# A change to a kernel

A Trainium2 kernel in raw Bass for eight cores. Each change is traced through the code before it is run; then its result is given, and at the end why.

## The inputs

From the reference program:

~~~python
kernel_name = 'mk_conv_preact_d2_conv_nchw256_b1e158'
_drawn_inputs = setup_inputs
def setup_inputs(seed: int = 0):
    np.random.seed(seed)
    _w = jnp.asarray
    def _rec_inputs():
        import jax
        import jax.numpy as jnp
        _gk = jax.random.key(seed)
        x = -0.000125 + 0.9999 * jax.random.normal(jax.random.fold_in(_gk, 1), (8, 256, 128, 128), jnp.float32)
        return x
    x = _rec_inputs()
    def _L0_conv_setup():
        import jax, jax.numpy as jnp
        import numpy as np
        HEADS = 4
        DIM_HEAD = 32
        EPS = 1e-05
        key = jax.random.key(seed)
        ks = jax.random.split(key, 4)
        B, dim, H, W = (8, 256, 128, 128)
        hidden = HEADS * DIM_HEAD
        x = jax.random.normal(ks[0], (B, dim, H, W), dtype=jnp.float32)
        qkv_w = jax.random.normal(ks[1], (3 * hidden, dim), dtype=jnp.float32) * (1.0 / np.sqrt(dim))
        conv_w = jax.random.normal(ks[2], (dim, hidden), dtype=jnp.float32) * (1.0 / np.sqrt(hidden))
        conv_b = jax.random.normal(ks[3], (dim,), dtype=jnp.float32) * 0.01
        gamma = jnp.ones((dim,), dtype=jnp.float32)
        beta = jnp.zeros((dim,), dtype=jnp.float32)
        return {'x': x, 'qkv_w': qkv_w, 'conv_w': conv_w, 'conv_b': conv_b, 'gamma': gamma, 'beta': beta}
    _L0_conv_all = _L0_conv_setup()
    _L0_conv_in = {k: v for k, v in _L0_conv_all.items() if k in ('qkv_w', 'conv_w', 'conv_b', 'gamma', 'beta', )}
    del _L0_conv_all
    def _L1_conv_setup():
        import jax, jax.numpy as jnp
        import numpy as np
        key = jax.random.key(seed)
        k1, k2, k3, k4 = jax.random.split(key, 4)
        B, C, O, H, W = (32, 256, 256, 56, 56)
        HID = max(C // 16, 8)
        x = jax.random.normal(k1, (B, C, H, W), dtype=jnp.float32)
        w_conv = jax.random.normal(k2, (O, C, 1, 1), dtype=jnp.float32) / np.sqrt(C)
        w_se1 = jax.random.normal(k3, (HID, C), dtype=jnp.float32) / np.sqrt(C)
        w_se_out = jax.random.normal(k4, (O * C, HID), dtype=jnp.float32) / np.sqrt(HID)
        return {'x': x, 'w_conv': w_conv, 'w_se1': w_se1, 'w_se_out': w_se_out}
    _L1_conv_all = _L1_conv_setup()
    _L1_conv_in = {k: v for k, v in _L1_conv_all.items() if k in ('w_conv', 'w_se1', 'w_se_out', )}
    del _L1_conv_all
    return {
        "x": x,
        "L0_conv_qkv_w": _L0_conv_in["qkv_w"],
        "L0_conv_conv_w": _L0_conv_in["conv_w"],
        "L0_conv_conv_b": _L0_conv_in["conv_b"],
        "L0_conv_gamma": _L0_conv_in["gamma"],
        "L0_conv_beta": _L0_conv_in["beta"],
        "L1_conv_w_conv": _L1_conv_in["w_conv"],
        "L1_conv_w_se1": _L1_conv_in["w_se1"],
        "L1_conv_w_se_out": _L1_conv_in["w_se_out"],
    }
def setup_inputs(seed=0):
    import zlib
    import numpy as np
    out = dict(_drawn_inputs(seed))
    spreads = {'L0_conv_gamma': (1.0, 0.6), 'L0_conv_beta': (0.0, 0.1)}
    factors = {'L0_conv_qkv_w': 8.0, 'L0_conv_conv_w': 8.0, 'L0_conv_conv_b': 8.0}
    for name, (base, spread) in spreads.items():
        noise = np.random.default_rng([zlib.crc32(name.encode()), seed]).standard_normal(out[name].shape)
        drawn = base * np.exp(spread * noise) if base else spread * noise
        out[name] = jnp.asarray(drawn.astype(out[name].dtype))
    for name, factor in factors.items():
        out[name] = (out[name] * factor).astype(out[name].dtype)
    return out
~~~

## The kernel

This version passes the check below. Parts that the changes do not touch are left out, as marked.

~~~python
import concourse.bass as bass
from concourse import mybir
from contextlib import ExitStack
F32 = mybir.dt.float32
F32R = mybir.dt.float32r
ALU = mybir.AluOpType
ACT = mybir.ActivationFunctionType
AXX = mybir.AxisListType.X
P = 128
HEADS, DH = 4, 32
HID = HEADS * DH
GC = 8
T = 512
NT = T // P
EPS = 1e-5
BIG = 3.0e38
PARTS = ((0, 0), (0, 1), (1, 0))
TERMS_PE = 8
def block_program(nc, x, x_tok, qkv_t, conv_t, vecs_in, w1_t, se1_t, se_w, out):
    NCH = x.shape[0]
    NH = x.shape[2]
    N = NCH * T
    C = NH * P
    J = se1_t.shape[2]
    S1C = C + 2
    TERMS_DVE = J - TERMS_PE
    PAIRS = NCH // 2
    pieces = [(c, 2) for c in range(0, NCH - 8, 2)] + [(c, 1) for c in range(NCH - 8, NCH - 1)]
    q_dram = nc.dram_tensor("q_dram", (NCH, P, T), F32, kind="Internal").ap()
    se_dram = nc.dram_tensor("se_dram", (P, J, C), F32, kind="Internal").ap()
    ctx = ExitStack()
    with ctx:
        def sb(name, shape, dtype=F32):
            return ctx.enter_context(nc.sbuf_tensor(name, shape, dtype))
        def sem(name):
            return ctx.enter_context(nc.semaphore(name))
        x_sb = sb("x_sb", [P, NCH, NH, T])
# ... lines 38 to 43 left out
        WB = wT[:, :, 0:C]
        wqk = sb("wqk", [P, 2, NH, 2 * HID], F32R)
        MThl = wqk[:, :, :, :].rearrange("p s h o -> p (s h o)")[:, 0:2 * C].rearrange("p (s c) -> p s c", s=2)
# ... lines 47 to 50 left out
        work = sb("work", [P, 8 * T])
# ... lines 52 to 56 left out
        e_hl = sb("e_hl", [P, NT, 2, P], F32R)
        WS = e_hl[:, :, :, :].rearrange("p t s c -> p (t s c)").rearrange("p (s h o) -> p s h o", s=2, h=NH)
        xhl = sb("xhl", [P, 2, 2, NH, T], F32R)
        qhl = sb("qhl", [P, 2, 2 * T], F32R)
        qhl_tok = qhl[:, :, :].rearrange("p u (t s c) -> p u t s c", t=NT, s=2)
        x1_first = qhl[:, :, :].rearrange("p u n -> p (u n)").rearrange("p (s h n) -> p s h n", s=2, h=NH)
        xt = sb("xt", [P, 2, NT * C])
        xt_v = xt[:, :, :].rearrange("p u (t c) -> p u t c", t=NT)
        xt_hl = sb("xt_hl", [P, NT, S1C + C], F32R)
        ql = [xt[:, :, :].rearrange("p u c -> p (u c)")[:, n * T:(n + 1) * T] for n in range(4)]
        qm = sb("qm", [P, NT * HEADS])
        qsum = sb("qsum", [P, NT * HEADS])
        negk = sb("negk", [P, 1])
        negmax = sb("negmax", [P, 2])
        alpha = sb("alpha", [P, 2])
        acc = sb("acc", [P, S1C])
# ... lines 73 to 77 left out
        MT = sb("MT", [P, C])
# ... lines 79 to 89 left out
        qs = bn_rest[:, 0:NCH]
        qinv = bn_rest[:, NCH:NCH + 2 * NT * HEADS].rearrange("p (u a) -> p u a", u=2)
        hid = convT[:, 0:4 * J].rearrange("p (s j) -> p s j", s=4)
        se1R = convT[:, 4 * J:(4 + NH) * J].rearrange("p (h j) -> p h j", h=NH)
        sq = convT[:, (4 + NH) * J:(4 + NH) * J + NH * PAIRS].rearrange("p (h c) -> p h c", h=NH)
        xt_flat = xt_hl[:, :, :].rearrange("p t c -> p (t c)")
        q_parts = [WS[:, :, :, :].rearrange("p s h o -> p s (h o)")]
        q_parts += [qhl[:, u, :].rearrange("p (s n) -> p s n", s=2) for u in range(2)]
        q_parts += [xt_flat[:, 0:2 * T].rearrange("p (s n) -> p s n", s=2)]
        NQB = len(q_parts)
        scratch = xt_flat[:, 2 * T:4 * T].rearrange("p (c n) -> p c n", c=2)
        se_sb = [xhl[:, :, :, :, :].rearrange("p u s h n -> p (u s h n)").bitcast(F32).rearrange("p (j o) -> p j o", j=J),
                 work[:, :].rearrange("p (j o) -> p j o", j=J)]
        diag = [xt[:, :, :].rearrange("p u c -> p (u c)")[:, n * P:(n + 1) * P] for n in range(TERMS_PE)]
        PS = ctx.enter_context(nc.psum_tensor("PS", [P, 8, T], F32))
        ps_k = [PS[:, 0, :], PS[:, 7, :]]
        ps_qc, ps_qt, ps_eT, ps_qT = PS[:, 1, :], PS[:, 2, :], PS[:, 3, :], PS[:, 4, :]
        ps_S, ps_gram = PS[:, 5, 0:S1C], PS[:, 6, 0:2 * HID]
        ring = [PS[:, 0, :], PS[:, 7, :], PS[:, 1, :], PS[:, 2, :]]
        ps_sT, ps_ctx = [PS[:, 3, 0:P], PS[:, 2, 0:P]], PS[:, 3, C:C + P]
        ps_mt, ps_gm = PS[:, 5, 0:C], PS[:, 3, 0:C]
        ps_wb = [PS[:, 5, 0:C], PS[:, 6, 0:C]]
        ps_gmean, ps_gvar, ps_const = (PS[:, 4, n:n + NH] for n in (0, 8, 16))
        ps_hid = PS[:, 4, 32:32 + J]
        ps_ymean, ps_yvar = PS[:, 4, 64:64 + NH], PS[:, 4, 72:72 + NH]
# ... lines 115 to 118 left out
        se_bounced, se_in = sem("se_bounced"), [sem(f"se_in{h}") for h in range(NH)]
# ... lines 120 to 127 left out
        eT_ps, eh_ready, el_ready, S_ps, acc_done = (sem(n) for n in ("eT_ps", "eh_ready", "el_ready", "S_ps", "acc_done"))
        xth_ready, xtl_ready = sem("xth_ready"), sem("xtl_ready")
        qc_ps, qc_sb, qt_ps, q_shift = (sem(n) for n in ("qc_ps", "qc_sb", "qt_ps", "q_shift"))
        q_exp, q_inv, qn_ready, qh_ready, ql_ready = (sem(n) for n in ("q_exp", "q_inv", "qn_ready", "qh_ready", "ql_ready"))
        qT_ps, qT_sb, gram_ps = sem("qT_ps"), sem("qT_sb"), sem("gram_ps")
        q_st = [sem(f"q_st{u}") for u in range(2)]
        sT_ps, sT_act, sT_dve, ctx_ps, ctxm_ready, mt_ps = (
            sem(n) for n in ("sT_ps", "sT_act", "sT_dve", "ctx_ps", "ctxm_ready", "mt_ps"))
        mth_ready, mtl_ready, mt_ready = (sem(n) for n in ("mth_ready", "mtl_ready", "mt_ready"))
        gram_ready, mu_ready, gm_ps, ymean_ps, pz_ready, yvar_ps, yvar_ready, ydev_ready = (
            sem(n) for n in ("gram_ready", "mu_ready", "gm_ps", "ymean_ps", "pz_ready", "yvar_ps", "yvar_ready", "ydev_ready"))
        q_in = [sem(f"q_in{n}") for n in range(4)]
        mixh_dve, mixh_act, mixl_ready = sem("mixh_dve"), sem("mixh_act"), sem("mixl_ready")
        ring_full, ring_used, sq_done = sem("ring_full"), sem("ring_used"), sem("sq_done")
        mean1_ready, gmean1_ps, var1_ready, gvar1_ps, gvar1_ready, dev1_ready = (
            sem(n) for n in ("mean1_ready", "gmean1_ps", "var1_ready", "gvar1_ps", "gvar1_ready", "dev1_ready"))
        se1r_ready, hidden_ps, hidden_exp, hid_ready = (sem(n) for n in ("se1r_ready", "hidden_ps", "hidden_exp", "hid_ready"))
        diag_ready, wb_step, wb_ps, wb_ready, wsh_ready, ws_ready, const_ps = (
            sem(n) for n in ("diag_ready", "wb_step", "wb_ps", "wb_ready", "wsh_ready", "ws_ready", "const_ps"))
        x1h_ready, x1l_pool, x1l_dve, x1_used = (sem(n) for n in ("x1h_ready", "x1l_pool", "x1l_dve", "x1_used"))
        stored = sem("stored")
        SE_PIECES = 4
        SE_IN = 16 * SE_PIECES
        MIXED = NH * NCH
        block = ctx.enter_context(nc.Block())
        def mix_high_ready(engine, n):
            engine.wait_ge(q_in[n % 4], 16 * (n // 4 + 1))
            if n >= NQB:
                engine.wait_ge(ring_full, NH * (n - NQB + 1))
            elif n in (1, 2):
                engine.wait_ge(gram_ps, NCH - 2 + n)
            else:
                engine.wait_ge(S_ps, NCH)
        @block.sync
        def _(sp):
            for n, (c, size) in enumerate(pieces):
                sp.dma_start(x_sb[:, c:c + size, :, :].rearrange("p c h n -> p c (h n)"),
                             x[c:c + size].rearrange("c p h n -> p c (h n)")).then_inc(x_in[n], 16)
                if n == 1:
                    sp.dma_start(wT[:, :, :], qkv_t).then_inc(wqk_in, 16)
            for h in range(NH):
                sp.dma_start(x_sb[:, NCH - 1, h, :], x[NCH - 1, :, h, :]).then_inc(x_last[h], 16)
            def load_tokens(g):
                u = g % 2
                if g >= 2:
                    sp.wait_ge(xtl_ready, g - 1)
                sp.dma_start(xt_v[:, u, :, :], x_tok[g]).then_inc(xt_in[u], 16)
            def spill(g):
                sp.wait_ge(qT_sb, g + 1)
                sp.dma_start(q_dram[g], qT[:, g % 2, :]).then_inc(q_st[g % 2], 16)
            def load_queries(n):
                if n >= 4:
                    sp.wait_ge(mixl_ready, n - 3)
                sp.dma_start(ql[n % 4], q_dram[n]).then_inc(q_in[n % 4], 16)
            for g in range(2):
                load_tokens(g)
            sp.dma_start(convT[:, :], conv_t).then_inc(wc_in, 16)
            sp.dma_start(vecs[:, :, :], vecs_in).then_inc(vec_in, 16)
            sp.dma_start(w1T[:, :, :], w1_t).then_inc(w1_in, 16)
            sp.dma_start(se1T[:, :, :], se1_t).then_inc(se1_in, 16)
            sp.dma_start(se_dram, se_w[0]).then_inc(se_bounced, 16)
            for g in range(NCH):
                if g >= 1:
                    spill(g - 1)
                if g + 2 < NCH:
                    load_tokens(g + 2)
            for u in range(2):
                sp.wait_ge(q_st[u], 16 * (NCH // 2 - 1))
            sp.wait_ge(xtl_ready, NCH - 1)
            for n in range(2):
                load_queries(n)
            sp.wait_ge(xtl_ready, NCH)
            for n in range(2, 4):
                load_queries(n)
            spill(NCH - 1)
            for u in range(2):
                sp.wait_ge(q_st[u], 16 * (NCH // 2))
            sp.wait_ge(gram_ps, NCH)
            sp.wait_ge(se_bounced, 16)
            for n in range(4, NCH):
                load_queries(n)
                k, rest = divmod(n - 6, 3)
                if rest == 0 and 0 <= k < NH * SE_PIECES:
                    h, k = divmod(k, SE_PIECES)
                    js = slice(k * (J // SE_PIECES), (k + 1) * (J // SE_PIECES))
                    sp.dma_start(se_sb[h][:, js, :], (se_dram, se_w[1])[h][:, js, :]).then_inc(se_in[h], 16)
            for n in range(NCH):
                if n < NCH - 1:
                    sp.wait_ge(ring_used, MIXED + NH * (n + 1))
                    sp.dma_start(out[n], x_sb[:, n, :, :]).then_inc(stored, 16)
                else:
                    for h in range(NH):
                        sp.wait_ge(ring_used, MIXED + NH * n + h + 1)
                        sp.dma_start(out[n, :, h, :], x_sb[:, n, h, :]).then_inc(stored, 16)
            sp.wait_ge(stored, 16 * (NCH - 1 + NH))
        @block.gpsimd
        def _(pool):
            gp = nc.gpsimd
            steps = [0]
            def step(ins):
                steps[0] += 1
                ins.then_inc(pool_step, 1)
                pool.wait_ge(pool_step, steps[0])
            step(gp.memset(ident[:, :], 0.0))
            step(gp.affine_select(out=ident[:, :], in_=ident[:, :], compare_op=ALU.not_equal, fill=1.0,
# ... lines 233 to 242 left out
            pool.sem_inc(consts, 1)
            pool.wait_ge(xgvar_ready, 1)
            gp.tensor_tensor(RR, S1, powers[:, :], ALU.pow).then_inc(xdev_ready, 1)
            def low_tokens(g):
                pool.wait_ge(xth_ready, g + 1)
                gp.tensor_tensor(xt_hl[:, :, S1C:S1C + C], xt_v[:, g % 2, :, :], xt_hl[:, :, 0:C].bitcast(F32),
                                 ALU.subtract).then_inc(xtl_ready, 1)
            low_tokens(0)
            for g in range(NCH):
                u = g % 2
                pool.wait_ge(q_inv, g + 1)
                q4 = q_sb[:, u, :, :].rearrange("p (t e) d -> p t e d", e=HEADS)
                gp.tensor_tensor(q4, q4, qinv[:, u, :].rearrange("p (t e) -> p t e", e=HEADS)[:, :, :, None]
                                 .to_broadcast([P, NT, HEADS, DH]), ALU.mult).then_inc(qn_ready, 1)
                if g + 1 < NCH:
                    low_tokens(g + 1)
                if g == NCH - 1:
                    break
                pool.wait_ge(qh_ready, g + 1)
                gp.tensor_tensor(qhl_tok[:, u, :, 1, :], q_tok[:, u, :, :], qhl_tok[:, u, :, 0, :].bitcast(F32),
                                 ALU.subtract).then_inc(ql_ready, 1)
            def mix_low(n):
                pool.wait_ge((mixh_dve, mixh_act)[n % 2], n // 2 + 1)
                gp.tensor_tensor(q_parts[n % NQB][:, 1, :], ql[n % 4], q_parts[n % NQB][:, 0, :].bitcast(F32),
                                 ALU.subtract).then_inc(mixl_ready, 1)
            for n in range(2):
                mix_low(n)
            pool.wait_ge(yvar_ready, 1)
            gp.tensor_tensor(RS, VB, powers[:, :], ALU.pow).then_inc(ydev_ready, 1)
            for n in range(2, NCH):
                mix_low(n)
            def low(n, h):
                pool.wait_ge(x1h_ready, NH * n + h + 1)
                dst = x1_first if n == 0 else xhl[:, n % 2, :, :, :]
                gp.tensor_tensor(dst[:, 1, h, :], x_sb[:, n, h, :], dst[:, 0, h, :].bitcast(F32),
                                 ALU.subtract).then_inc(x1l_pool, 1)
            pool.wait_ge(gvar1_ready, 1)
            gp.tensor_tensor(R1, S1, powers[:, :], ALU.pow).then_inc(dev1_ready, 1)
            for h in range(NH):
                low(0, h)
# ... lines 283 to 285 left out
        def _(act):
# ... lines 287 to 291 left out
            def high(g):
                if g >= 2:
                    act.wait_ge(qc_ps, g - 1)
                sc.activation(xhl[:, g % 2, 0, :, :], x_sb[:, g, :, :], ACT.Copy).then_inc(xh_ready, 1)
            act.wait_ge(x_in[0], 16)
            for g in range(2):
                high(g)
            act.wait_ge(xdev_ready, 1)
            for w in (1, 0):
                cols = slice(w * HID, (w + 1) * HID)
                for h in range(NH):
                    sc.activation(wqk[:, 0, h, cols], wT[:, h, cols], ACT.Copy, scale=RR[:, h:h + 1]).then_inc(wh_ready, 1)
            def exp_k(g):
                u = g % 2
                act.wait_ge(negmax_ready, g + 1)
                if g >= 2:
                    act.wait_ge(eT_ps, g - 1)
                sc.activation(e_k[:, u, :], ps_k[u], ACT.Exp, bias=negmax[:, u:u + 1]).then_inc(ek_ready, 1)
                if g >= 2:
                    act.wait_ge(acc_done, g - 1)
                sc.activation(alpha[:, u:u + 1], negmax[:, 1 - u:2 - u], ACT.Exp, scale=-1.0,
                              bias=negmax[:, u:u + 1]).then_inc(alpha_ready, 1)
            def copy_eT(g):
                act.wait_ge(eT_ps, g + 1)
                if g >= 1:
                    act.wait_ge(S_ps, g)
                sc.activation(e_hl[:, :, 0, :], ps_eT.rearrange("p (t c) -> p t c", t=NT), ACT.Copy).then_inc(eh_ready, 1)
            def high_tokens(g):
                act.wait_ge(xt_in[g % 2], 16 * (g // 2 + 1))
                if g >= 1:
                    act.wait_ge(S_ps, g)
                sc.activation(xt_hl[:, :, 0:C], xt_v[:, g % 2, :, :], ACT.Copy).then_inc(xth_ready, 1)
            def copy_qc(g):
                act.wait_ge(qc_ps, g + 1)
                if g >= 2:
                    act.wait_ge(qt_ps, g - 1)
                sc.activation(qc[:, g % 2, :], ps_qc, ACT.Identity, bias=qbias[:, 0:1]).then_inc(qc_sb, 1)
            def exp_q(g):
                act.wait_ge(q_shift, g + 1)
                sc.activation(q_sb[:, g % 2, :, :], q_sb[:, g % 2, :, :], ACT.Exp).then_inc(q_exp, 1)
            def high_q(g):
                act.wait_ge(qn_ready, g + 1)
                if g >= 2:
                    act.wait_ge(gram_ps, g - 1)
                sc.activation(qhl_tok[:, g % 2, :, 0, :], q_tok[:, g % 2, :, :], ACT.Copy).then_inc(qh_ready, 1)
            def copy_qT(g):
                act.wait_ge(qT_ps, g + 1)
                if g >= 2:
                    act.wait_ge(q_st[g % 2], 16 * (g // 2))
                sc.activation(qT[:, g % 2, :], ps_qT, ACT.Copy, accum_out=qs[:, g:g + 1]).then_inc(qT_sb, 1)
            high_tokens(0)
            act.wait_ge(qbias_ps, 1)
            sc.activation(qbias[:, :], ps_qbias, ACT.Copy).then_inc(qbias_ready, 1)
            for g in range(NCH + 1):
                if g >= 1:
# ... lines 347 to 358 left out
                if 1 <= g < NCH:
                    high_tokens(g)
                if g + 2 < NCH:
                    high(g + 2)
            act.wait_ge(vbias_ps, 1)
            sc.activation(vbias[:, :], ps_vbias, ACT.Copy).then_inc(vbias_ready, 1)
            high_q(NCH - 1)
            copy_qT(NCH - 1)
            act.wait_ge(sT_ps, 1)
            sc.activation(sT[:, 0, :], ps_sT[0], ACT.Copy, scale=RR[:, 0:1]).then_inc(sT_act, 1)
            act.wait_ge(mt_ps, 1)
            sc.activation(MT[:, :], ps_mt, ACT.Copy).then_inc(mt_ready, 1)
            sc.activation(MThl[:, 0, :], ps_mt, ACT.Copy).then_inc(mth_ready, 1)
            def squares(n):
                for h in range(NH):
                    act.wait_ge(ring_used, NH * (2 * n + 1) + h + 1)
                    if n + h >= 1:
                        act.wait_ge(sq_done, NH * n + h)
                    sc.activation(scratch, x_sb[:, 2 * n:2 * n + 2, h, :], ACT.Square, bias=NB[:, h:h + 1],
                                  accum_out=sq[:, h, n:n + 1]).then_inc(sq_done, 1)
            def mix_high(n):
                if n < NCH:
                    mix_high_ready(act, n)
                    sc.activation(q_parts[n % NQB][:, 0, :], ql[n % 4], ACT.Copy).then_inc(mixh_act, 1)
            for n in range(1, NQB, 2):
                mix_high(n)
            for n in range(PAIRS):
                mix_high(NQB + 2 * n + 1)
                squares(n)
            act.wait_ge(ring_full, MIXED)
            for h in range(NH):
                sc.activation(x1_first[:, 0, h, :], x_sb[:, 0, h, :], ACT.Copy).then_inc(x1h_ready, 1)
            act.wait_ge(hidden_ps, 1)
            sc.activation(hid[:, 0, :], ps_hid, ACT.Exp, scale=-1.0).then_inc(hidden_exp, 1)
            act.wait_ge(hid_ready, 1)
            for n in range(TERMS_PE):
                j = TERMS_DVE + n
                sc.activation(diag[n], ident[:, :], ACT.Copy, scale=hid[:, 3, j:j + 1]).then_inc(diag_ready, 1)
            for h in range(NH):
                act.wait_ge(wb_ready, h + 1)
                sc.activation(WS[:, 0, h, :], WB[:, h, :], ACT.Copy, scale=R1[:, h:h + 1]).then_inc(wsh_ready, 1)
            for n in range(1, NCH):
                for h in range(NH):
                    if n >= 3:
                        if h == 0:
                            act.wait_ge(x1_used, n - 2)
                        else:
                            act.wait_ge(ring_full, MIXED + NH * (n - 1))
                    sc.activation(xhl[:, n % 2, 0, h, :], x_sb[:, n, h, :], ACT.Copy).then_inc(x1h_ready, 1)
        @block.tensor
        def _(pe):
# ... lines 410 to 412 left out
            def warm(n):
                for _ in range(n):
                    mm(ps_k[0][:, 0:P], ident[:, :], ident[:, :], start=True, stop=True)
            pe.wait_ge(x_in[-3], 16)
            warm(16)
            pe.wait_ge(xstat_ready, 1)
            mm(ps_gmean, group[:, :], mv[:, :, 0], start=True, stop=True).then_inc(xmean_ps, 1)
            pe.wait_ge(xvar_ready, 1)
            mm(ps_gvar, group[:, :], SVAR, start=True, stop=True).then_inc(xgvar_ps, 1)
            def project(dst, g, w):
                n = 0
                for h in range(NH):
                    if g == 0:
                        pe.wait_ge(wl_ready, NH * (1 - w) + h + 1)
                    for a, b in PARTS:
                        last = mm(dst, wqk[:, a, h, w * HID:(w + 1) * HID], xhl[:, g % 2, b, h, :],
                                  start=(n == 0), stop=(n == len(PARTS) * NH - 1))
                        n += 1
                return last
            def product_k(g):
                pe.wait_ge(xl_ready, g + 1)
                if g >= 2:
                    pe.wait_ge(ek_ready, g - 1)
                project(ps_k[g % 2], g, 1).then_inc(k_ps, 1)
            def product_q(g):
                if g >= 1:
                    pe.wait_ge(qc_sb, g)
                project(ps_qc, g, 0).then_inc(qc_ps, 1)
            def tokens_of(dst, src):
                for t in range(NT):
                    last = transpose(dst[:, t * P:(t + 1) * P], src[:, t * P:(t + 1) * P], ident[:, :])
                return last
            def transpose_k(g):
                pe.wait_ge(ek_ready, g + 1)
                if g >= 1:
                    pe.wait_ge(el_ready, g)
                tokens_of(ps_eT, e_k[:, g % 2, :]).then_inc(eT_ps, 1)
            def transpose_q(g):
                pe.wait_ge(qc_sb, g + 1)
                if g >= 1:
                    pe.wait_ge(q_shift, g)
                tokens_of(ps_qt, qc[:, g % 2, :]).then_inc(qt_ps, 1)
            def transpose_back(g):
                pe.wait_ge(qn_ready, g + 1)
                if g >= 1:
                    pe.wait_ge(qT_sb, g)
                for t in range(NT):
                    last = transpose(ps_qT[:, t * P:(t + 1) * P], q_tok[:, g % 2, t, :], ident[:, :])
                last.then_inc(qT_ps, 1)
            def product_S(g):
                pe.wait_ge(el_ready, g + 1)
                pe.wait_ge(xtl_ready, g + 1)
                if g >= 1:
                    pe.wait_ge(acc_done, g)
                for t in range(NT):
                    high, low = xt_hl[:, t, 0:S1C], xt_hl[:, t, S1C:S1C + C]
                    mm(ps_S, e_hl[:, t, 0, :], high, start=(t == 0), stop=False)
                    mm(ps_S[:, 0:C], e_hl[:, t, 0, :], low, start=False, stop=False)
                    last = mm(ps_S, e_hl[:, t, 1, :], high, start=False, stop=(t == NT - 1))
                last.then_inc(S_ps, 1)
            def gram_matrix(g):
                pe.wait_ge(ql_ready, g + 1)
                for t in range(NT):
                    last = mm(ps_gram, qhl_tok[:, g % 2, t, 0, :],
                              qhl_tok[:, g % 2, t, :, :].rearrange("p s c -> p (s c)"),
                              start=(g == 0 and t == 0), stop=(g == NCH - 1 and t == NT - 1))
                last.then_inc(gram_ps, 1)
# ... lines 480 to 525 left out
            pe.wait_ge(ctxm_ready, 1)
            mm(ps_mt, ctxm[:, :], convT[:, :], start=True, stop=True).then_inc(mt_ps, 1)
            def mixed(n):
                pe.wait_ge(mixl_ready, n + 1)
                for h in range(NH):
                    if n >= 2:
                        pe.wait_ge(ring_used, NH * (n - 2) + h + 1)
                    for m, (a, b) in enumerate(PARTS):
                        last = mm(ring[n % 2 * NH + h], MThl[:, a, h * P:(h + 1) * P], q_parts[n % NQB][:, b, :],
                                  start=(m == 0), stop=(m == len(PARTS) - 1))
                    last.then_inc(ring_full, 1)
            pe.wait_ge(qc_sb, NCH)
            pe.wait_ge(q_shift, NCH)
            warm(2)
            pe.wait_ge(mt_ready, 1)
            pe.wait_ge(gram_ready, 1)
            mm(ps_gm, gram_q[:, :], MT[:, :], start=True, stop=True).then_inc(gm_ps, 1)
            pe.wait_ge(mu_ready, 1)
            for h in range(NH):
                ins = mm(ps_ymean[:, h:h + 1], MT[:, h * P:(h + 1) * P], mu[:, 1:2], start=True, stop=True)
            ins.then_inc(ymean_ps, 1)
            pe.wait_ge(pz_ready, 1)
            for h in range(NH):
                ins = mm(ps_yvar[:, h:h + 1], pz[:, h * P:(h + 1) * P], ones[:, 0:1], start=True, stop=True)
            ins.then_inc(yvar_ps, 1)
            pe.wait_ge(mtl_ready, 1)
            for n in range(NCH):
                mixed(n)
            pe.wait_ge(ring_used, MIXED - 2)
            warm(8)
            pe.wait_ge(mean1_ready, 1)
            mm(ps_gmean, group[:, :], MEAN1, start=True, stop=True).then_inc(gmean1_ps, 1)
            warm(3)
            pe.wait_ge(var1_ready, 1)
            mm(ps_gvar, group[:, :], SVAR, start=True, stop=True).then_inc(gvar1_ps, 1)
            pe.wait_ge(w1_in, 16)
            warm(6)
# ... lines 563 to 569 left out
            for h in range(NH):
                pe.wait_ge(se_in[h], SE_IN)
                for n in range(TERMS_PE):
                    if h == 0:
# ... lines 574 to 576 left out
            for n in range(NCH):
                parts = x1_first if n == 0 else xhl[:, n % 2, :, :, :]
                for o in range(NH):
                    pe.wait_ge(ring_used, MIXED + NH * (n - 2) + o + 1)
                order = [(h, o) for h in range(NH) for o in range(NH)]
                if n == NCH - 1:
# ... lines 583 to 605 left out
        def _(dve):
            v_ = nc.vector
            def low(g):
                dve.wait_ge(xh_ready, g + 1)
                v_.tensor_tensor(xhl[:, g % 2, 1, :, :], x_sb[:, g, :, :], xhl[:, g % 2, 0, :, :].bitcast(F32),
                                 ALU.subtract).then_inc(xl_ready, 1)
# ... lines 612 to 648 left out
            def maximum_k(g):
                u = g % 2
                dve.wait_ge(k_ps, g + 1)
                v_.tensor_reduce(negk[:, :], ps_k[u], axis=AXX, op=ALU.max, negate=True)
                dve.drain()
                if g >= 1:
                    dve.wait_ge(alpha_ready, g)
                v_.tensor_tensor(negmax[:, u:u + 1], negmax[:, 1 - u:2 - u], negk[:, :], ALU.min)\
                  .then_inc(negmax_ready, 1)
            def shift_q(g):
                u = g % 2
                dve.wait_ge(qt_ps, g + 1)
                q4 = ps_qt.rearrange("p (t e d) -> p t e d", t=NT, d=DH)
                qm4 = qm[:, :].rearrange("p (t e) -> p t e", e=HEADS)
                v_.tensor_reduce(qm4, q4, axis=AXX, op=ALU.max)
                dve.drain()
                if g >= 2:
                    dve.wait_ge(qT_ps, g - 1)
                    dve.wait_ge(ql_ready, g - 1)
                v_.tensor_tensor(q_sb[:, u, :, :].rearrange("p (t e) d -> p t e d", e=HEADS), q4,
                                 qm4[:, :, :, None].to_broadcast([P, NT, HEADS, DH]), ALU.subtract).then_inc(q_shift, 1)
            def sums_q(g):
                u = g % 2
                dve.wait_ge(q_exp, g + 1)
                v_.tensor_reduce(qsum[:, :], q_sb[:, u, :, :], axis=AXX, op=ALU.add)
                dve.drain()
                if g >= 2:
                    dve.wait_ge(qn_ready, g - 1)
                v_.reciprocal(qinv[:, u, :], qsum[:, :]).then_inc(q_inv, 1)
            def accumulate(g):
                u = g % 2
                dve.wait_ge(S_ps, g + 1)
                dve.wait_ge(alpha_ready, g + 1)
                v_.scalar_tensor_tensor(acc[:, :], acc[:, :], alpha[:, u:u + 1], ps_S, ALU.mult, ALU.add)\
                  .then_inc(acc_done, 1)
            def low_e(g):
                dve.wait_ge(eh_ready, g + 1)
                v_.tensor_tensor(e_hl[:, :, 1, :], ps_eT.rearrange("p (t c) -> p t c", t=NT),
                                 e_hl[:, :, 0, :].bitcast(F32), ALU.subtract).then_inc(el_ready, 1)
            for g in range(NCH + 1):
                if g >= 1:
# ... lines 690 to 704 left out
            dve.drain()
            u = (NCH - 1) % 2
            dve.wait_ge(qh_ready, NCH)
            v_.tensor_tensor(qhl_tok[:, u, :, 1, :], q_tok[:, u, :, :], qhl_tok[:, u, :, 0, :].bitcast(F32),
                             ALU.subtract).then_inc(ql_ready, 1)
            def mix_high(n):
                if n % 2 == 0 and n < NCH:
                    mix_high_ready(dve, n)
                    v_.tensor_copy(q_parts[n % NQB][:, 0, :], ql[n % 4]).then_inc(mixh_dve, 1)
            v_.reciprocal(sinv[:, :], acc[:, C:C + 1])
            dve.wait_ge(sT_ps, 1)
            v_.tensor_scalar(sT[:, 1, :], ps_sT[1], RR[:, 1:2], None, ALU.mult).then_inc(sT_dve, 1)
            mix_high(0)
            dve.wait_ge(vbias_ready, 1)
            dve.wait_ge(ctx_ps, 1)
            v_.scalar_tensor_tensor(ctxm[:, :], ps_ctx, sinv[:, 0:1], vbias[:, :], ALU.mult, ALU.add)
            dve.drain()
            v_.tensor_tensor(ctxm[:, :], ctxm[:, :], headmask[:, :], ALU.mult).then_inc(ctxm_ready, 1)
            dve.wait_ge(gram_ps, NCH)
            v_.tensor_copy(gram[:, :], ps_gram)
            dve.drain()
# ... lines 726 to 729 left out
            dve.drain()
            v_.tensor_scalar(mu[:, 1:2], mu[:, 0:1], 1.0 / N, None, ALU.mult).then_inc(mu_ready, 1)
            dve.wait_ge(mth_ready, 1)
            v_.tensor_tensor(MThl[:, 1, :], MT[:, :], MThl[:, 0, :].bitcast(F32), ALU.subtract).then_inc(mtl_ready, 1)
            dve.wait_ge(vec_in, 16)
            dve.wait_ge(gm_ps, 1)
# ... lines 736 to 743 left out
            dve.drain()
            dve.wait_ge(yvar_ps, 1)
            for h in range(NH):
                ins = v_.tensor_scalar(VB[:, h:h + 1], ps_yvar[:, h:h + 1], VAR1[:, h:h + 1], EPS, ALU.subtract, ALU.max)
            ins.then_inc(yvar_ready, 1)
            v_.tensor_tensor(TT, vecs[:, 0, :], TT, ALU.subtract)
            mix_high(2)
            dve.wait_ge(ydev_ready, 1)
            v_.tensor_tensor(A, RS, vecs[:, 1, :], ALU.mult)
            dve.drain()
            def add_mixed(n):
                for h in range(NH):
                    dve.wait_ge(ring_full, NH * n + h + 1)
                    v_.scalar_tensor_tensor(x_sb[:, n, h, :], ring[n % 2 * NH + h], A[:, h:h + 1], x_sb[:, n, h, :],
                                            ALU.mult, ALU.add).then_inc(ring_used, 1)
            for n in range(NCH):
                add_mixed(n)
                mix_high(n + NQB)
            v_.tensor_tensor(AD, A, DELTA, ALU.mult)
            v_.tensor_tensor(CC, TT, A, ALU.mult)
            dve.drain()
            v_.tensor_tensor(MEAN1, mv[:, :, 0], AD, ALU.add)
            v_.tensor_tensor(CC, CC, vecs[:, 2, :], ALU.add)
            dve.drain()
            v_.tensor_tensor(MEAN1, MEAN1, CC, ALU.add).then_inc(mean1_ready, 1)
            v_.tensor_tensor(D2, AD, AD, ALU.mult)
            dve.wait_ge(gmean1_ps, 1)
            v_.tensor_tensor(DEV1, MEAN1, ps_gmean, ALU.subtract)
            v_.tensor_tensor(VEC, CC, ps_gmean, ALU.subtract)
            dve.drain()
            v_.tensor_tensor(DEV, DEV1, DEV1, ALU.mult)
            dve.drain()
            v_.tensor_tensor(D2, DEV, D2, ALU.subtract)
            dve.wait_ge(sq_done, NH * PAIRS)
            v_.tensor_reduce(SQS, sq[:, :, :], axis=AXX, op=ALU.add)
            dve.drain()
            v_.scalar_tensor_tensor(SVAR, SQS, 1.0 / N, D2, ALU.mult, ALU.add).then_inc(var1_ready, 1)
            for h in range(NH):
                v_.tensor_scalar(spread[:, h, :], ones[:, :], DEV1[:, h:h + 1], None, ALU.mult)
            dve.wait_ge(gvar1_ps, 1)
            v_.tensor_scalar(S1, ps_gvar, EPS, None, ALU.add).then_inc(gvar1_ready, 1)
            dve.wait_ge(se1_in, 16)
            dve.wait_ge(dev1_ready, 1)
# ... lines 787 to 793 left out
            dve.drain()
            v_.tensor_tensor(hid[:, 3, :], ps_hid, hid[:, 2, :], ALU.mult).then_inc(hid_ready, 1)
            dve.drain()
            for h in range(NH):
                dve.wait_ge(se_in[h], SE_IN)
            for j in range(TERMS_DVE):
                for h in range(NH):
# ... lines 801 to 808 left out
            for h in range(NH):
                dve.wait_ge(wb_ps, h + 1)
                v_.tensor_tensor(WB[:, h, :], WB[:, h, :], ps_wb[h], ALU.add).then_inc(wb_ready, 1)
                dve.wait_ge(wsh_ready, h + 1)
                v_.scalar_tensor_tensor(WS[:, 1, h, :], WB[:, h, :], R1[:, h:h + 1],
                                        WS[:, 0, h, :].bitcast(F32), ALU.mult, ALU.subtract).then_inc(ws_ready, 1)
            for n in range(NCH):
                if n + 1 < NCH:
# ... lines 817 to 827 left out
def kernel(x, L0_conv_qkv_w, L0_conv_conv_w, L0_conv_conv_b, L0_conv_gamma, L0_conv_beta,
# ... lines 829 to 833 left out
    B, C, H, W = x.shape
    N, NH = H * W, C // P
    NCH = N // T
# ... lines 837 to 839 left out
    J = np.asarray(L1_conv_w_se1).shape[0]
# ... lines 841 to 855 left out
    ins = [nc.dram_tensor(name, a.shape, mybir.dt.from_np(a.dtype), kind="ExternalInput").ap()
           for name, a in maps[0].items()]
    out = nc.dram_tensor("x2", maps[0]["x"].shape, F32, kind="ExternalOutput").ap()
# ... lines 859 to 863 left out
~~~

## The check

Each version is built for the chip and then run in the instruction-level simulator with its race detector on. The run must end, and the outputs must be finite and agree with the reference within bounds. A version can fail by a data race, a semaphore race, a deadlock, NaN or inf, wrong values, a read of memory that it has not written, or a refusal by the build. The simulator fills memory that was never written with NaN and refuses most reads of bytes that still belong to an earlier tile. The race detector takes semaphore waits and drains, with what follows from them, as order. Queue order serves between TensorE's matmuls and transposes, except in the row-tile case below; on another engine it does not order a compute instruction's write after an earlier compute instruction's read, whatever the distance. It also counts as data races, when nothing orders them, two engines on one PSUM bank and 32-partition quadrant, reads included; two matmuls from different row tiles of one tiling mode into one bank and quadrant; and two Pool instructions in which different Q7 cores both read or both write the same 16 partitions, the cores being counted from each operand's start partition. A wait on an engine's compute instruction covers its earlier compute instructions. Most reads of SBUF or PSUM bytes last written under another tensor's name are refused, padding included.

## Change 1, to the kernel above

~~~diff
--- before.py
+++ after.py
@@ -3,6 +3,7 @@
 from contextlib import ExitStack
 F32 = mybir.dt.float32
 F32R = mybir.dt.float32r
+BF16 = mybir.dt.bfloat16
 ALU = mybir.AluOpType
 ACT = mybir.ActivationFunctionType
 AXX = mybir.AxisListType.X
@@ -63,7 +64,6 @@
         xt = sb("xt", [P, 2, NT * C])
         xt_v = xt[:, :, :].rearrange("p u (t c) -> p u t c", t=NT)
         xt_hl = sb("xt_hl", [P, NT, S1C + C], F32R)
-        ql = [xt[:, :, :].rearrange("p u c -> p (u c)")[:, n * T:(n + 1) * T] for n in range(4)]
         qm = sb("qm", [P, NT * HEADS])
         qsum = sb("qsum", [P, NT * HEADS])
         negk = sb("negk", [P, 1])
@@ -93,11 +93,19 @@
         se1R = convT[:, 4 * J:(4 + NH) * J].rearrange("p (h j) -> p h j", h=NH)
         sq = convT[:, (4 + NH) * J:(4 + NH) * J + NH * PAIRS].rearrange("p (h c) -> p h c", h=NH)
         xt_flat = xt_hl[:, :, :].rearrange("p t c -> p (t c)")
-        q_parts = [WS[:, :, :, :].rearrange("p s h o -> p s (h o)")]
-        q_parts += [qhl[:, u, :].rearrange("p (s n) -> p s n", s=2) for u in range(2)]
-        q_parts += [xt_flat[:, 0:2 * T].rearrange("p (s n) -> p s n", s=2)]
-        NQB = len(q_parts)
-        scratch = xt_flat[:, 2 * T:4 * T].rearrange("p (c n) -> p c n", c=2)
+        pair_slots = [xhl[:, 0, :, :, :],
+                      xt_flat[:, 0:4 * T].rearrange("p (c s n) -> p c s n", c=2, s=2),
+                      qhl[:, :, :].rearrange("p c (s n) -> p c s n", s=2)]
+        q_pairs = [pair_slots[n % 3] if n < 12 else pair_slots[1 + n % 2] for n in range(PAIRS)]
+        q_before = [n - 3 if n < 12 else (10, 11, 12, 13)[n - 12] for n in range(PAIRS)]
+        raw_slots = [xt[:, u, :].rearrange("p (c n) -> p c n", c=2) for u in range(2)]
+        raw_slots += [work[:, 2 * w * T:2 * (w + 1) * T].rearrange("p (c n) -> p c n", c=2) for w in (3, 0, 1)]
+        raw_slot = [n % 5 if n < 10 else (n - 10) % 3 for n in range(PAIRS)]
+        raw_use = [raw_slot[:n + 1].count(raw_slot[n]) for n in range(PAIRS)]
+        q_raw = [raw_slots[raw_slot[n]] for n in range(PAIRS)]
+        raw_before = [n - 5 if n < 13 else n - 3 for n in range(PAIRS)]
+        scratch = work[:, 4 * T:6 * T].bitcast(BF16).rearrange("p (c n) -> p c n", c=4)
+        scratch_last = e_hl[:, :, :, :].rearrange("p t s c -> p (t s c)").rearrange("p (c n) -> p c n", c=2)
         se_sb = [xhl[:, :, :, :, :].rearrange("p u s h n -> p (u s h n)").bitcast(F32).rearrange("p (j o) -> p j o", j=J),
                  work[:, :].rearrange("p (j o) -> p j o", j=J)]
         diag = [xt[:, :, :].rearrange("p u c -> p (u c)")[:, n * P:(n + 1) * P] for n in range(TERMS_PE)]
@@ -105,6 +113,7 @@
         ps_k = [PS[:, 0, :], PS[:, 7, :]]
         ps_qc, ps_qt, ps_eT, ps_qT = PS[:, 1, :], PS[:, 2, :], PS[:, 3, :], PS[:, 4, :]
         ps_S, ps_gram = PS[:, 5, 0:S1C], PS[:, 6, 0:2 * HID]
+        mix_ring = [PS[:, 2 * n:2 * n + 2, :] for n in range(4)]
         ring = [PS[:, 0, :], PS[:, 7, :], PS[:, 1, :], PS[:, 2, :]]
         ps_sT, ps_ctx = [PS[:, 3, 0:P], PS[:, 2, 0:P]], PS[:, 3, C:C + P]
         ps_mt, ps_gm = PS[:, 5, 0:C], PS[:, 3, 0:C]
@@ -136,8 +145,8 @@
         mth_ready, mtl_ready, mt_ready = (sem(n) for n in ("mth_ready", "mtl_ready", "mt_ready"))
         gram_ready, mu_ready, gm_ps, ymean_ps, pz_ready, yvar_ps, yvar_ready, ydev_ready = (
             sem(n) for n in ("gram_ready", "mu_ready", "gm_ps", "ymean_ps", "pz_ready", "yvar_ps", "yvar_ready", "ydev_ready"))
-        q_in = [sem(f"q_in{n}") for n in range(4)]
-        mixh_dve, mixh_act, mixl_ready = sem("mixh_dve"), sem("mixh_act"), sem("mixl_ready")
+        q_in = [sem(f"q_in{n}") for n in range(5)]
+        mixh_dve, mixh_act, mixh_pool, mixl_ready = (sem(n) for n in ("mixh_dve", "mixh_act", "mixh_pool", "mixl_ready"))
         ring_full, ring_used, sq_done = sem("ring_full"), sem("ring_used"), sem("sq_done")
         mean1_ready, gmean1_ps, var1_ready, gvar1_ps, gvar1_ready, dev1_ready = (
             sem(n) for n in ("mean1_ready", "gmean1_ps", "var1_ready", "gvar1_ps", "gvar1_ready", "dev1_ready"))
@@ -148,16 +157,19 @@
         stored = sem("stored")
         SE_PIECES = 4
         SE_IN = 16 * SE_PIECES
-        MIXED = NH * NCH
+        MIXED = NH * PAIRS
+        SQUARES = PAIRS // 2 + 1
         block = ctx.enter_context(nc.Block())
         def mix_high_ready(engine, n):
-            engine.wait_ge(q_in[n % 4], 16 * (n // 4 + 1))
-            if n >= NQB:
-                engine.wait_ge(ring_full, NH * (n - NQB + 1))
-            elif n in (1, 2):
-                engine.wait_ge(gram_ps, NCH - 2 + n)
+            engine.wait_ge(q_in[raw_slot[n]], 16 * raw_use[n])
+            if n >= 3:
+                engine.wait_ge(ring_full, NH * (q_before[n] + 1))
+            elif n == 0:
+                engine.wait_ge(qc_ps, NCH - 1)
+            elif n == 1:
+                engine.wait_ge(S_ps, NCH)
             else:
-                engine.wait_ge(S_ps, NCH)
+                engine.wait_ge(gram_ps, NCH)
         @block.sync
         def _(sp):
             for n, (c, size) in enumerate(pieces):
@@ -176,9 +188,13 @@
                 sp.wait_ge(qT_sb, g + 1)
                 sp.dma_start(q_dram[g], qT[:, g % 2, :]).then_inc(q_st[g % 2], 16)
             def load_queries(n):
-                if n >= 4:
-                    sp.wait_ge(mixl_ready, n - 3)
-                sp.dma_start(ql[n % 4], q_dram[n]).then_inc(q_in[n % 4], 16)
+                if n >= 5:
+                    sp.wait_ge(mixl_ready, raw_before[n] + 1)
+                sp.dma_start(q_raw[n], q_dram[2 * n:2 * n + 2].rearrange("c p n -> p c n"))\
+                  .then_inc(q_in[raw_slot[n]], 16)
+            def load_se(h, k):
+                js = slice(k * (J // SE_PIECES), (k + 1) * (J // SE_PIECES))
+                sp.dma_start(se_sb[h][:, js, :], (se_dram, se_w[1])[h][:, js, :]).then_inc(se_in[h], 16)
             for g in range(2):
                 load_tokens(g)
             sp.dma_start(convT[:, :], conv_t).then_inc(wc_in, 16)
@@ -194,23 +210,36 @@
             for u in range(2):
                 sp.wait_ge(q_st[u], 16 * (NCH // 2 - 1))
             sp.wait_ge(xtl_ready, NCH - 1)
-            for n in range(2):
-                load_queries(n)
+            load_queries(0)
+            sp.wait_ge(qt_ps, NCH)
+            load_queries(2)
+            sp.wait_ge(eT_ps, NCH)
+            load_queries(3)
             sp.wait_ge(xtl_ready, NCH)
-            for n in range(2, 4):
-                load_queries(n)
+            load_queries(1)
             spill(NCH - 1)
+            sp.wait_ge(ql_ready, NCH)
+            load_queries(4)
             for u in range(2):
                 sp.wait_ge(q_st[u], 16 * (NCH // 2))
-            sp.wait_ge(gram_ps, NCH)
             sp.wait_ge(se_bounced, 16)
-            for n in range(4, NCH):
+            sp.wait_ge(qc_ps, NCH)
+            for n in range(5, PAIRS):
                 load_queries(n)
-                k, rest = divmod(n - 6, 3)
-                if rest == 0 and 0 <= k < NH * SE_PIECES:
-                    h, k = divmod(k, SE_PIECES)
-                    js = slice(k * (J // SE_PIECES), (k + 1) * (J // SE_PIECES))
-                    sp.dma_start(se_sb[h][:, js, :], (se_dram, se_w[1])[h][:, js, :]).then_inc(se_in[h], 16)
+                if n in (8, 9):
+                    load_se(0, n - 6)
+                if n == 12:
+                    load_se(1, 0)
+                if n == 13:
+                    load_se(1, 1)
+                    sp.wait_ge(ring_full, NH * 10)
+                    load_se(0, 0)
+                if n == 14:
+                    load_se(0, 1)
+            sp.wait_ge(sq_done, NH * (SQUARES - 2))
+            load_se(1, 2)
+            sp.wait_ge(mixl_ready, PAIRS)
+            load_se(1, 3)
             for n in range(NCH):
                 if n < NCH - 1:
                     sp.wait_ge(ring_used, MIXED + NH * (n + 1))
@@ -261,15 +290,25 @@
                 pool.wait_ge(qh_ready, g + 1)
                 gp.tensor_tensor(qhl_tok[:, u, :, 1, :], q_tok[:, u, :, :], qhl_tok[:, u, :, 0, :].bitcast(F32),
                                  ALU.subtract).then_inc(ql_ready, 1)
+            def mix_high(n):
+                mix_high_ready(pool, n)
+                gp.tensor_copy(q_pairs[n][:, :, 0, :], q_raw[n]).then_inc(mixh_pool, 1)
             def mix_low(n):
-                pool.wait_ge((mixh_dve, mixh_act)[n % 2], n // 2 + 1)
-                gp.tensor_tensor(q_parts[n % NQB][:, 1, :], ql[n % 4], q_parts[n % NQB][:, 0, :].bitcast(F32),
+                if n == 1:
+                    pool.wait_ge(mixh_dve, 1)
+                elif n % 2 == 0:
+                    pool.wait_ge(mixh_act, n // 2 + 1)
+                else:
+                    pool.wait_ge(mixh_pool, n // 2)
+                gp.tensor_tensor(q_pairs[n][:, :, 1, :], q_raw[n], q_pairs[n][:, :, 0, :].bitcast(F32),
                                  ALU.subtract).then_inc(mixl_ready, 1)
-            for n in range(2):
+            for n in range(3):
                 mix_low(n)
             pool.wait_ge(yvar_ready, 1)
             gp.tensor_tensor(RS, VB, powers[:, :], ALU.pow).then_inc(ydev_ready, 1)
-            for n in range(2, NCH):
+            for n in range(3, PAIRS):
+                if n % 2 == 1:
+                    mix_high(n)
                 mix_low(n)
             def low(n, h):
                 pool.wait_ge(x1h_ready, NH * n + h + 1)
@@ -362,29 +401,31 @@
                     high(g + 2)
             act.wait_ge(vbias_ps, 1)
             sc.activation(vbias[:, :], ps_vbias, ACT.Copy).then_inc(vbias_ready, 1)
+            def mix_high(n):
+                mix_high_ready(act, n)
+                sc.activation(q_pairs[n][:, :, 0, :], q_raw[n], ACT.Copy).then_inc(mixh_act, 1)
+            mix_high(0)
             high_q(NCH - 1)
             copy_qT(NCH - 1)
             act.wait_ge(sT_ps, 1)
             sc.activation(sT[:, 0, :], ps_sT[0], ACT.Copy, scale=RR[:, 0:1]).then_inc(sT_act, 1)
+            mix_high(2)
             act.wait_ge(mt_ps, 1)
             sc.activation(MT[:, :], ps_mt, ACT.Copy).then_inc(mt_ready, 1)
             sc.activation(MThl[:, 0, :], ps_mt, ACT.Copy).then_inc(mth_ready, 1)
-            def squares(n):
-                for h in range(NH):
-                    act.wait_ge(ring_used, NH * (2 * n + 1) + h + 1)
-                    if n + h >= 1:
-                        act.wait_ge(sq_done, NH * n + h)
-                    sc.activation(scratch, x_sb[:, 2 * n:2 * n + 2, h, :], ACT.Square, bias=NB[:, h:h + 1],
-                                  accum_out=sq[:, h, n:n + 1]).then_inc(sq_done, 1)
-            def mix_high(n):
-                if n < NCH:
-                    mix_high_ready(act, n)
-                    sc.activation(q_parts[n % NQB][:, 0, :], ql[n % 4], ACT.Copy).then_inc(mixh_act, 1)
-            for n in range(1, NQB, 2):
-                mix_high(n)
-            for n in range(PAIRS):
-                mix_high(NQB + 2 * n + 1)
-                squares(n)
+            def squares(n, h):
+                pairs = (2 * n, 2) if n < SQUARES - 2 else (SQUARES - 2 + n, 1)
+                act.wait_ge(ring_used, NH * (sum(pairs) - 1) + h + 1)
+                if n + h >= 1:
+                    act.wait_ge(sq_done, NH * n + h)
+                sc.activation(scratch if pairs[1] == 2 else scratch_last, x_sb[:, 2 * pairs[0]:2 * sum(pairs), h, :], ACT.Square,
+                              bias=NB[:, h:h + 1], accum_out=sq[:, h, n:n + 1]).then_inc(sq_done, 1)
+            mix_high(4)
+            for n in range(SQUARES):
+                squares(n, 0)
+                if 2 * n + 6 < PAIRS:
+                    mix_high(2 * n + 6)
+                squares(n, 1)
             act.wait_ge(ring_full, MIXED)
             for h in range(NH):
                 sc.activation(x1_first[:, 0, h, :], x_sb[:, 0, h, :], ACT.Copy).then_inc(x1h_ready, 1)
@@ -530,9 +571,10 @@
                 for h in range(NH):
                     if n >= 2:
                         pe.wait_ge(ring_used, NH * (n - 2) + h + 1)
-                    for m, (a, b) in enumerate(PARTS):
-                        last = mm(ring[n % 2 * NH + h], MThl[:, a, h * P:(h + 1) * P], q_parts[n % NQB][:, b, :],
-                                  start=(m == 0), stop=(m == len(PARTS) - 1))
+                    for c in range(2):
+                        for m, (a, b) in enumerate(PARTS):
+                            last = mm(mix_ring[n % 2 * NH + h][:, c, :], MThl[:, a, h * P:(h + 1) * P],
+                                      q_pairs[n][:, c, b, :], start=(m == 0), stop=(m == len(PARTS) - 1))
                     last.then_inc(ring_full, 1)
             pe.wait_ge(qc_sb, NCH)
             pe.wait_ge(q_shift, NCH)
@@ -549,7 +591,9 @@
                 ins = mm(ps_yvar[:, h:h + 1], pz[:, h * P:(h + 1) * P], ones[:, 0:1], start=True, stop=True)
             ins.then_inc(yvar_ps, 1)
             pe.wait_ge(mtl_ready, 1)
-            for n in range(NCH):
+            for n in range(PAIRS):
+                if n == 1:
+                    pe.wait_ge(yvar_ready, 1)
                 mixed(n)
             pe.wait_ge(ring_used, MIXED - 2)
             warm(8)
@@ -708,13 +752,12 @@
             v_.tensor_tensor(qhl_tok[:, u, :, 1, :], q_tok[:, u, :, :], qhl_tok[:, u, :, 0, :].bitcast(F32),
                              ALU.subtract).then_inc(ql_ready, 1)
             def mix_high(n):
-                if n % 2 == 0 and n < NCH:
-                    mix_high_ready(dve, n)
-                    v_.tensor_copy(q_parts[n % NQB][:, 0, :], ql[n % 4]).then_inc(mixh_dve, 1)
+                mix_high_ready(dve, n)
+                v_.tensor_copy(q_pairs[n][:, :, 0, :], q_raw[n]).then_inc(mixh_dve, 1)
             v_.reciprocal(sinv[:, :], acc[:, C:C + 1])
             dve.wait_ge(sT_ps, 1)
             v_.tensor_scalar(sT[:, 1, :], ps_sT[1], RR[:, 1:2], None, ALU.mult).then_inc(sT_dve, 1)
-            mix_high(0)
+            mix_high(1)
             dve.wait_ge(vbias_ready, 1)
             dve.wait_ge(ctx_ps, 1)
             v_.scalar_tensor_tensor(ctxm[:, :], ps_ctx, sinv[:, 0:1], vbias[:, :], ALU.mult, ALU.add)
@@ -747,18 +790,16 @@
                 ins = v_.tensor_scalar(VB[:, h:h + 1], ps_yvar[:, h:h + 1], VAR1[:, h:h + 1], EPS, ALU.subtract, ALU.max)
             ins.then_inc(yvar_ready, 1)
             v_.tensor_tensor(TT, vecs[:, 0, :], TT, ALU.subtract)
-            mix_high(2)
             dve.wait_ge(ydev_ready, 1)
             v_.tensor_tensor(A, RS, vecs[:, 1, :], ALU.mult)
             dve.drain()
             def add_mixed(n):
                 for h in range(NH):
                     dve.wait_ge(ring_full, NH * n + h + 1)
-                    v_.scalar_tensor_tensor(x_sb[:, n, h, :], ring[n % 2 * NH + h], A[:, h:h + 1], x_sb[:, n, h, :],
-                                            ALU.mult, ALU.add).then_inc(ring_used, 1)
-            for n in range(NCH):
+                    v_.scalar_tensor_tensor(x_sb[:, 2 * n:2 * n + 2, h, :], mix_ring[n % 2 * NH + h], A[:, h:h + 1],
+                                            x_sb[:, 2 * n:2 * n + 2, h, :], ALU.mult, ALU.add).then_inc(ring_used, 1)
+            for n in range(PAIRS):
                 add_mixed(n)
-                mix_high(n + NQB)
             v_.tensor_tensor(AD, A, DELTA, ALU.mult)
             v_.tensor_tensor(CC, TT, A, ALU.mult)
             dve.drain()
@@ -774,8 +815,8 @@
             v_.tensor_tensor(DEV, DEV1, DEV1, ALU.mult)
             dve.drain()
             v_.tensor_tensor(D2, DEV, D2, ALU.subtract)
-            dve.wait_ge(sq_done, NH * PAIRS)
-            v_.tensor_reduce(SQS, sq[:, :, :], axis=AXX, op=ALU.add)
+            dve.wait_ge(sq_done, NH * SQUARES)
+            v_.tensor_reduce(SQS, sq[:, :, 0:SQUARES], axis=AXX, op=ALU.add)
             dve.drain()
             v_.scalar_tensor_tensor(SVAR, SQS, 1.0 / N, D2, ALU.mult, ALU.add).then_inc(var1_ready, 1)
             for h in range(NH):
~~~

### Trace

1. Hunks in order. Each line gives what changes and what it touches.
 - `BF16` is added and the four `ql` buffers are removed.
 - `pair_slots`, `q_pairs`, `q_before`: three two-chunk split buffers over `xhl[:, 0]`, `xt_flat`, `qhl`.
 - `raw_slots`, `raw_slot`, `raw_use`, `raw_before`: five raw buffers over `xt` and `work`. `scratch` moves to `work[4T:6T]`, and `scratch_last` is put on `e_hl`.
 - `mix_ring`: four PSUM bank pairs.
 - `q_in` grows to five semaphores, `mixh_pool` is new, `MIXED = NH * PAIRS`, and `SQUARES = PAIRS // 2 + 1`.
 - `mix_high_ready` gets new conditions.
 - SP: paired `load_queries`, a new `load_se`, and a new order of loads.
 - Pool: a `mix_high` for odd n ≥ 3. ACT: even `mix_high` and wider `squares`. PE: `mixed` over two chunks, with a `yvar_ready` wait. DVE: paired `add_mixed` and a reduce over `SQUARES`.

2. Constants: one image per core gives N = 16384, NCH = 32, NH = 2, C = 256, J = 16, PAIRS = 16, MIXED = 32 and SQUARES = 9. Squares n = 0..6 take pairs (2n, 2), n = 7 takes pair 14 and n = 8 takes pair 15. All 32 chunks are covered once, and `sq[:, :, 0:9]` fits the 16 columns.

3. Shapes.
 - `xhl[:, 0]` is [P,2,2,512], `xt_flat[:, 0:2048]` lies inside 4·514 = 2056, and `qhl` holds 2048. All match (c, s, n).
 - `scratch` is 1024 fp32 words seen as 2048 bf16, [P,4,512], matching `x_sb[:, 4n:4n+4, h, :]`.
 - `scratch_last` is [P,2,512] and is used when `pairs[1] == 1`.
 These agree.

4. Is a split slot rewritten before PE has read it? Pair 3 waits `ring_full` 2 (pair 0, slot 0). Pair 11 (slot 2) waits for pair 8, which is 18. Pair 12 takes slot 1, last held by pair 10, and waits 22. Pair 15 takes slot 2 after pair 13 and waits 28. The `q_before` list is right. `xhl[:, 0]` is last used by pair 9.

5. PSUM: does `mixed` meet an unread bank? Even pairs use banks 0-3 and odd pairs 4-7.
 - Bank 3 held `ps_gm`; PE passes `pz_ready` first, though the DVE lines that read `ps_gm` are left out.
 - Bank 5 held `ps_mt`, read by ACT before `mth_ready`, which precedes `mtl_ready`.
 - Bank 4's `ps_yvar` is read before `yvar_ready`, for which pair 1 waits.
 Each later pair waits `ring_used` NH(n-2)+h+1. `warm(8)` writes bank 0 after `ring_used` 30, when pair 14 has been read and pair 15 only occupies banks 4-7. This is sound on the printed lines.

6. Each `mixed` bank gets its own three-matmul group with `start=(m == 0)`. The Trainium skill's PSUM page says a first-matmul flag clears bits only in its own bank and quadrants, so the two chunks of a pair do not clear each other. `add_mixed` has one PSUM tensor input, which is legal.

7. Raw buffers. Slot 0 = `xt[:, 0]`, 1 = `xt[:, 1]`, 2 = work[3072:4096], 3 = work[0:1024], 4 = work[1024:2048]. `raw_slot` for n = 0..15 is 0,1,2,3,4,0,1,2,3,4,0,1,2,0,1,2. The waits: n = 5 needs pair 0 and waits `mixl_ready` 1; n = 10 needs pair 5 and waits 6; n = 12 needs pair 7 and waits 8; n = 13 needs pair 10 and waits 11; n = 15 needs pair 12 and waits 13. Each reload of a raw slot is covered for its own slot.

8. Do the `load_se` DMAs respect the same buffers? `se_sb[h]` is [P,16,256], so piece k covers elements 1024k to 1024k+1023.
 - `load_se(0, 2)` and `(0, 3)` write `xhl[:, 1]` after `qc_ps` 32.
 - `load_se(0, 0)` and `(0, 1)` write `xhl[:, 0]` after `ring_full` 20, the end of pair 9.
 - `load_se(1, 1)` at n = 13 writes work[1024:2048], slot 4, last holding pair 9. The wait of 11 just passed covers it.
 - `load_se(1, 0)` at `if n == 12:` writes work[0:1024], slot 3. Slot 3's last tenant is pair 8, so `mixl_ready` 9 is needed. SP's largest wait so far is `sp.wait_ge(mixl_ready, raw_before[n] + 1)` with `raw_before[12]` = 7, so 8.

9. Can anything else order that DMA after pair 8's reads? Between the n = 12 load and `load_se(1, 0)` there is no wait. The earlier SP waits in this loop are 1, 2, ..., 7 for n = 5..11. `sp.wait_ge(ring_full, NH * 10)` comes only under `n == 13`. Value 8 says that `mix_low` 0..7 are done. The readers of pair 8 are `sc.activation(q_pairs[n][:, :, 0, :], q_raw[n], ACT.Copy)` with n = 8 on ACT and `mix_low(8)` on Pool, whose increment is the ninth. `mix_low(8)` starts right after `mix_low(7)`, so the weight DMA can write slot 3 while Pool still reads it. If the timing is unlucky, pair 8's low half also comes from weights. The bytes are shared whatever views lie in the left-out lines, because both names are slices of `work`.

10. `scratch` on work[2048:3072]: `squares(0, 0)` waits only `ring_used` 3. The views of `work` are left out, so whether `qT` lies there, still being read by spills 30 and 31, cannot be settled. SP waits for those only after load 4, and nothing printed passes that wait to ACT before `squares(0, 0)`. It stays open and the verdict does not need it.

11. Pieces at the end: `load_se(1, 2)` on `scratch` waits `sq_done` 14, all seven uses of `scratch`, since n = 7 and 8 use `scratch_last`. `load_se(1, 3)` on slot 2 waits `mixl_ready` 16. Those two close. `WS` is rewritten by ACT after `wb_ready`, behind `sq_done` 18 through DVE.

12. Deadlock? Pair 14's `mix_high` on ACT sits between `squares(4, 0)` and `squares(4, 1)` and needs `ring_full` 26, pair 12. Pair 12's high half was issued one trip earlier. SP's load 14 needs `mixl_ready` 12, and its `ring_full` 20 needs only pair 9. No cycle is visible.

13. Weighing: the build and the semaphore order look sound. The fault met is `load_se(1, 0)` at n = 12, one `mixl_ready` count short of pair 8's reads. It is an unordered DMA write against Pool's read on every schedule. Wrong values are possible behind it, but the race comes first. The forecast is a data race.

Verdict before the run: it fails with a data race (chance of passing: 4 in 100).

### Result

The version failed with a data race.

~~~text
RaceCondition: Single-core race (core 0)
WRITE(work) without proper synchronization with prior op READ(work) which is Activation instruction #307, but this WRITE is only synchronized with Activation instructions through #304. The current op is SDMA packets on HWDGE queue of SP (qSPDynamicHW) engines 0,1,2,3,4,5,6,7,8,9,10,11,12,13,14,15 (#106 on engine 0).
Prior Instruction I-1459 : ACT Activation wait:S[ring_full]>=12 out=[dt.float32r@qhl_set:[[2048, 128], [1024, 2], [1, 512]]] in=[dt.float32@work_set:[[4096, 128], [1, 1024]], 0, 1, 0] func=ActivationFunctionType.Copy  update:S[mixh_act]++1
Current Instruction I-239 :  SP DMACopy out=[dt.float32@work_set:[[4096, 128], [1, 1024]]] in=[dt.float32@se_w_set+524288:[[4096, 128], [1, 1024]]] queue=qSPDynamicHW mode=Copy oob_is_err=True cce_op=AluOpType.bypass single_packet=False ant_dge_precooked=True  update:S[se_in1]+=16
~~~

## Trying a fix

Steps 8 and 9 found it: the `se_in1` write is `load_se(1, 0)`, and Activation #307, waiting `ring_full` 12, is `mix_high(8)`, the other reader named there. A repair can supply `mixl_ready` 9 before that DMA; a wait beside it keeps the load order.

~~~diff
--- before.py
+++ after.py
@@ -230,4 +230,5 @@
                     load_se(0, n - 6)
                 if n == 12:
+                    sp.wait_ge(mixl_ready, 9)
                     load_se(1, 0)
                 if n == 13:
~~~

Count 9 comes from `mix_low(8)`, which itself waits for `mixh_act` 5 from `mix_high(8)`, so both readers of slot 3 precede the weight write. Pair 8 was loaded four trips earlier and needs only `ring_full` 12, so no deadlock is expected. The other `load_se` pieces are covered on the printed lines. The risk left is a later race in left-out views, or an accuracy miss; a pass is likelier. Chance of passing: 86 in 100.

The patched version passed the check.

The run confirms that `mixl_ready` 9 closes the reported race and that no other fault stops the version in the simulator; it was not run on a chip. The patch cures the fault. The next load on SP, load 13, waits for 11 anyway. Moving the call under `n == 13` is another way. "needs only `ring_full` 12" is incomplete: `squares(1, 0)`, ahead on ACT, waits `ring_used` 7 and `sq_done` 2.

## Why change 1 failed

The deciding rule is the check's: between SP's DMA and a read on ACT or Pool, only semaphore waits, drains and what follows from them give order. The Trainium skill's DMA page agrees that a DMA takes its order from semaphore waits on the issuing sequencer.

Before the change the raw queries lay in `ql`, a view of `xt`, so no raw query buffer shared `work` with `se_sb[1]`. SP also passed `sp.wait_ge(gram_ps, NCH)` before any weight piece.

On a chip weights could overwrite pair 8's raw queries mid-read (not run).

The trace in hindsight. The forecast was right. Step 8 decided it by comparing the count needed with the count held, and step 9 closed the other routes and named both readers. Step 13 keeps only Pool's read, while the message reports ACT's.

One clause of step 9 is false: `mix_low(8)` is Pool's next instruction after `mix_low(7)`, but it need not start right after it, since it first waits `mixh_act` 5. The missing order that step 9 found stands without that clause.

Step 10 rested on left-out `work` views. It looked for the spill wait itself on ACT, but `mix_high(4)` waits `q_in[4]` for load 4, which SP issues after both spills. Within one ring a later packet's write comes after an earlier packet's read, so this orders `squares(0, 0)` after the spills' reads where they share rings. The patched version keeps those lines and passes, which settles the doubt for the simulator only.

Step 5 left the reader of `ps_gm` to unseen lines, and step 2's one image per core was inferred. The passing run is consistent with them; the printed offset 524288 = 128·16·256 bears only on step 2's J and C.

To carry over. When a loop that reloads rotating buffers also drops a second tenant into one of them, find that slot's last readers and check that a wait the issuing queue has already passed, on their count or on one that follows from them, covers them. The wait for the load just issued is set for a different slot and need not cover this one.
